# Fold products reordered to alternate the two row halves of the PE array, with per-parity semaphores and a moved PSUM bank for one key block

A Trainium2 kernel in raw Bass, reviewed for correctness before it was run.

## The reference

~~~python
import numpy as np
import jax
import jax.numpy as jnp
def _softmax(x, axis=-1):
    return jax.nn.softmax(x, axis=axis)
def _gelu(x):
    return jax.nn.gelu(x, approximate=True)
def _silu(x):
    return jax.nn.silu(x)
def _sigmoid(x):
    return jax.nn.sigmoid(x)
def _layernorm(x, axis=-1, eps=1e-05):
    m = jnp.mean(x, axis=axis, keepdims=True)
    v = jnp.var(x, axis=axis, keepdims=True)
    return (x - m) / jnp.sqrt(v + eps)
def _scatter_add(tgt, idx, src, axis=0):
    return tgt.at[idx].add(src)
def _segment_sum(src, seg, n):
    return jax.ops.segment_sum(src, seg, n)
kernel_name = 'mk_xattn_ffn_d1_seqx_r4_242909'
def setup_inputs(seed: int=0):
    np.random.seed(seed)
    _w = jnp.asarray
    def _rec_inputs():
        import jax
        import jax.numpy as jnp
        _rk = jax.random.key(seed)
        x = 7.22e-05 + 1 * jax.random.normal(jax.random.fold_in(_rk, 1), (4, 1024, 256), jnp.float32)
        _lenS = 1024 - jax.random.randint(jax.random.fold_in(_rk, 7), (4,), 0, max(1, 1024 // 4) + 1, jnp.int32)
        _lenS2 = 77 - jax.random.randint(jax.random.fold_in(_rk, 8), (4,), 0, max(1, 77 // 4) + 1, jnp.int32)
        _ctx_1024P = jax.random.normal(jax.random.fold_in(_rk, 11), (4, 16, 256), jnp.float32)
        _ctx_1024c = jax.random.dirichlet(jax.random.fold_in(_rk, 511), 0.3 * jnp.ones((16,), jnp.float32), (4, 77))
        _ctx_1024t = jnp.einsum('bsk,bkd->bsd', _ctx_1024c, _ctx_1024P)
        _ctx_1024t = _ctx_1024t * jax.lax.rsqrt(jnp.mean(jnp.square(_ctx_1024t)) + 1e-12) * 0.953939
        ctx_1024 = 4.13588e-05 + 0.999923 * (_ctx_1024t + 0.3 * jax.random.normal(jax.random.fold_in(_rk, 611), (4, 77, 256), jnp.float32))
        fside_1x16xSxS2_0 = 8.74812e-05 + 1.00005 * jax.random.normal(jax.random.fold_in(_rk, 12), (1, 16, 1024, 77), jnp.float32)
        _validS = jnp.arange(1024)[None, :] < _lenS[:, None]
        _validS2 = jnp.arange(77)[None, :] < _lenS2[:, None]
        _causal = jnp.tril(jnp.ones((1024, 1024), dtype=bool))
        mask_Bx1x1xS2_ff0 = jnp.where(jnp.ones((4, 1, 1, 77), dtype=bool), 0.0, -1000000000.0).astype(jnp.float32)
        return (x, ctx_1024, fside_1x16xSxS2_0, mask_Bx1x1xS2_ff0)
    x, ctx_1024, fside_1x16xSxS2_0, mask_Bx1x1xS2_ff0 = _rec_inputs()
    def _L0_xattn_setup():
        import jax, jax.numpy as jnp
        import numpy as np
        HIDDEN = 256
        NUM_HEADS = 16
        HEAD_DIM = 64
        key = jax.random.key(seed)
        ks = jax.random.split(key, 8)
        B, Sq, Skv = (4, 512, 512)
        scale = 1.0 / np.sqrt(HIDDEN)
        inp = {'q_hidden_states': jax.random.normal(ks[0], (B, Sq, HIDDEN), jnp.float32), 'kv_hidden_states': jax.random.normal(ks[1], (B, Skv, HIDDEN), jnp.float32), 'attention_bias': jax.random.normal(ks[2], (1, NUM_HEADS, Sq, Skv), jnp.float32), 'attention_mask': jnp.zeros((B, 1, 1, Skv), jnp.float32), 'Wq': jax.random.normal(ks[3], (HIDDEN, NUM_HEADS * HEAD_DIM), jnp.float32) * scale, 'Wk': jax.random.normal(ks[4], (HIDDEN, NUM_HEADS * HEAD_DIM), jnp.float32) * scale, 'Wv': jax.random.normal(ks[5], (HIDDEN, NUM_HEADS * HEAD_DIM), jnp.float32) * scale, 'Wo': jax.random.normal(ks[6], (NUM_HEADS * HEAD_DIM, HIDDEN), jnp.float32) * scale}
        return inp
    _L0_xattn_all = _L0_xattn_setup()
    _L0_xattn_in = {k: v for k, v in _L0_xattn_all.items() if k in ('Wq', 'Wk', 'Wv', 'Wo')}
    del _L0_xattn_all
    def _L0_ffn_setup():
        import jax, jax.numpy as jnp
        import numpy as np
        import math
        BETA = 0.9
        THRESHOLD = 1.0
        NUM_STEPS = 5
        ALPHA = 2.0
        @jax.custom_vjp
        def spike_fn(u):
            return (u > 0).astype(u.dtype)
        def _spike_fwd(u):
            return (spike_fn(u), u)
        def _spike_bwd(u, g):
            s = jnp.pi / 2.0 * ALPHA * u
            return (g * (ALPHA / 2.0) / (1.0 + s * s),)
        spike_fn.defvjp(_spike_fwd, _spike_bwd)
        key = jax.random.key(seed)
        k1, k2, k3 = jax.random.split(key, 3)
        n_embd = 256
        x = jax.random.normal(k1, (4, 512, n_embd), dtype=jnp.float32)
        W_fc = jax.random.normal(k2, (4 * n_embd, n_embd), dtype=jnp.float32) / math.sqrt(n_embd)
        W_proj = jax.random.normal(k3, (n_embd, 4 * n_embd), dtype=jnp.float32) / math.sqrt(4 * n_embd)
        return {'x': x, 'W_fc': W_fc, 'W_proj': W_proj}
    _L0_ffn_all = _L0_ffn_setup()
    _L0_ffn_in = {k: v for k, v in _L0_ffn_all.items() if k in ('W_fc', 'W_proj')}
    del _L0_ffn_all
    return {'x': x, 'ctx_1024': ctx_1024, 'fside_1x16xSxS2_0': fside_1x16xSxS2_0, 'mask_Bx1x1xS2_ff0': mask_Bx1x1xS2_ff0, 'L0_xattn_Wq': _L0_xattn_in['Wq'], 'L0_xattn_Wk': _L0_xattn_in['Wk'], 'L0_xattn_Wv': _L0_xattn_in['Wv'], 'L0_xattn_Wo': _L0_xattn_in['Wo'], 'L0_ffn_W_fc': _L0_ffn_in['W_fc'], 'L0_ffn_W_proj': _L0_ffn_in['W_proj']}
def reference(x, ctx_1024, fside_1x16xSxS2_0, mask_Bx1x1xS2_ff0, L0_xattn_Wq, L0_xattn_Wk, L0_xattn_Wv, L0_xattn_Wo, L0_ffn_W_fc, L0_ffn_W_proj):
    import jax
    import jax.numpy as jnp
    def _L0_xattn_ref(q_hidden_states, kv_hidden_states, attention_bias, attention_mask, Wq, Wk, Wv, Wo):
        import jax, jax.numpy as jnp
        import numpy as np
        HIDDEN = 256
        NUM_HEADS = 16
        HEAD_DIM = 64
        B, Sq, D = q_hidden_states.shape
        Skv = kv_hidden_states.shape[1]
        H, Dh = (NUM_HEADS, HEAD_DIM)
        q = (q_hidden_states @ Wq).reshape(B, Sq, H, Dh)
        k = (kv_hidden_states @ Wk).reshape(B, Skv, H, Dh)
        v = (kv_hidden_states @ Wv).reshape(B, Skv, H, Dh)
        bias = attention_bias + attention_mask
        scores = jnp.einsum('bqhd,bkhd->bhqk', q, k) + bias
        probs = jax.nn.softmax(scores, axis=-1)
        attn = jnp.einsum('bhqk,bkhd->bqhd', probs, v)
        attn = attn.reshape(B, Sq, H * Dh)
        return attn @ Wo
    def _L0_ffn_ref(x, W_fc, W_proj):
        import jax, jax.numpy as jnp
        import numpy as np
        import math
        BETA = 0.9
        THRESHOLD = 1.0
        NUM_STEPS = 5
        ALPHA = 2.0
        @jax.custom_vjp
        def spike_fn(u):
            return (u > 0).astype(u.dtype)
        def _spike_fwd(u):
            return (spike_fn(u), u)
        def _spike_bwd(u, g):
            s = jnp.pi / 2.0 * ALPHA * u
            return (g * (ALPHA / 2.0) / (1.0 + s * s),)
        spike_fn.defvjp(_spike_fwd, _spike_bwd)
        h = jnp.square(jax.nn.relu(jnp.einsum('bsd,fd->bsf', x, W_fc)))
        y = jnp.einsum('bsf,df->bsd', h, W_proj)
        def step(mem, _):
            reset = jax.lax.stop_gradient(spike_fn(mem - THRESHOLD))
            mem_new = BETA * mem + y - reset * THRESHOLD
            spk = spike_fn(mem_new - THRESHOLD)
            return (mem_new, spk)
        mem0 = jnp.zeros_like(y)
        _, spks = jax.lax.scan(step, mem0, None, length=NUM_STEPS)
        return jnp.sum(spks, axis=0) / NUM_STEPS
    x = x + _L0_xattn_ref(_layernorm(x, axis=-1), ctx_1024, fside_1x16xSxS2_0, mask_Bx1x1xS2_ff0, L0_xattn_Wq, L0_xattn_Wk, L0_xattn_Wv, L0_xattn_Wo)
    x = x + _L0_ffn_ref(_layernorm(x, axis=-1), L0_ffn_W_fc, L0_ffn_W_proj)
    return x
_drawn_inputs = setup_inputs
def setup_inputs(seed=0):
    import zlib
    import numpy as np
    out = dict(_drawn_inputs(seed))
    spreads = {}
    factors = {}
    for name, (base, spread) in spreads.items():
        noise = np.random.default_rng([zlib.crc32(name.encode()), seed]).standard_normal(out[name].shape)
        drawn = base * np.exp(spread * noise) if base else spread * noise
        out[name] = jnp.asarray(drawn.astype(out[name].dtype))
    for name, factor in factors.items():
        out[name] = (out[name] * factor).astype(out[name].dtype)
    return out
~~~

## The kernel before

This version passed the check below.

Parts that the change does not touch are left out, as marked.

~~~python
from contextlib import ExitStack
import numpy as np
import concourse.bass as bass
from concourse import mybir
ALU = mybir.AluOpType
ACT = mybir.ActivationFunctionType
F32 = mybir.dt.float32
F32R = mybir.dt.float32r
AX_X = mybir.AxisListType.X
P = 128
B, SEQ, D = 4, 1024, 256
H, DH, KV = 16, 64, 77
F = 1024
HK = H * KV
DC = D // P
FC = F // P
PAIRS = B // 2 * SEQ // P
HALF = PAIRS // 2
HP = H * DH // P
CHUNKS = -(-HK // P)
LAST = HK - (CHUNKS - 1) * P
BANK = 512
EPS = 1e-5
BETA, THRESHOLD, NUM_STEPS = 0.9, 1.0, 5
SCORE_COLS = [(c, min(c + BANK, HK)) for c in range(0, HK, BANK)]
CHUNK_GROUPS = [range(c, min(c + 4, CHUNKS)) for c in range(0, CHUNKS, 4)]
PER_BANK = BANK // (2 * KV)
HEAD_GROUPS = [range(i, min(i + PER_BANK, HP)) for i in range(0, HP, PER_BANK)]
FOLD_STEPS = [(c, r, heads) for c in range(DC) for r in range(2) for heads in HEAD_GROUPS]
WK_HALVES = [slice(0, HP // 2 * P), slice(HP // 2 * P, HP * P)]
FOLDS, PER_CHUNK = len(FOLD_STEPS), len(FOLD_STEPS) // DC
PASSES = [(0, 0), (0, 1), (1, 0)]
def spike_count(y):
    one, beta = np.float32(THRESHOLD), np.float32(BETA)
    mem, count = np.float32(0), 0
    for _ in range(NUM_STEPS):
        reset = np.float32(mem - one > 0)
        mem = beta * mem + y - reset * one
        count += int(mem - one > 0)
    return count
def spike_thresholds():
    found = []
    for count in range(1, NUM_STEPS + 1):
        below, above = (int(np.float32(v).view(np.int32)) for v in (0.125, 2.0))
        while above - below > 1:
            middle = (below + above) // 2
            if spike_count(np.int32(middle).view(np.float32)) >= count:
                above = middle
            else:
                below = middle
        found.append(float(np.int32(below).view(np.float32)))
    return found
def build(nc, x, ctxT, bias, mask, wqT, wk, wv, wo, wfcT, wpT, out):
    theta = spike_thresholds()
    with ExitStack() as ctx:
        def sb(name, shape, dt=F32):
            return ctx.enter_context(nc.sbuf_tensor(name, shape, dt))
        def psum(name, cols):
            return ctx.enter_context(nc.psum_tensor(name, [P, cols], F32))
        def sem(name):
            return ctx.enter_context(nc.semaphore(name))
# ... lines 62 to 64 left out
        wait_slot = sb("wait_slot", [P, 1])
        a_hl = sb("a_hl", [P, 2, 2, DC, HK], F32R)
        vw_hl = sb("vw_hl", [P, 2, 2, CHUNKS, D], F32R)
        wfc_hl = sb("wfc_hl", [P, 2, DC, F], F32R)
        wp_hl = sb("wp_hl", [P, 2, FC, D], F32R)
        wqT_sb = sb("wqT_sb", [P, HP, D])
        wo_sb = sb("wo_sb", [P, HP, D])
        kT1 = sb("kT1", [P, HP, 2 * KV])
        vT1 = sb("vT1", [P, HP, 2 * KV])
        bias_sb = sb("bias_sb", [P, HK])
        mask_sb = sb("mask_sb", [P, B, KV])
        x_in = sb("x_in", [P, 2, D])
        s_ab = [sb("s_a", [P, HK]), sb("s_b", [P, HK])]
        xn = sb("xn", [P, 2, D])
        xT_hl = sb("xT_hl", [P, 2, DC, 2 * P], F32R)
        head_max = sb("head_max", [P, 2, H])
        head_sum = sb("head_sum", [P, 2, H])
# ... lines 82 to 86 left out
        with ExitStack() as early:
            def tmp(name, shape):
                return early.enter_context(nc.sbuf_tensor(name, shape, F32))
            wkv_sb = tmp("wkv_sb", [P, 2, DC, H * DH])
            ctxT_sb = tmp("ctxT_sb", [P, DC, B * KV])
            kT0 = tmp("kT0", [P, HP, 2 * KV])
            vT0 = tmp("vT0", [P, HP, 2 * KV])
            wfc_raw = tmp("wfc_raw", [P, DC, F])
            wp_raw = tmp("wp_raw", [P, FC, D])
        pT_hl = sb("pT_hl", [P, 2, CHUNKS * P], F32R)
        hT_hl = sb("hT_hl", [P, 2, FC, 2 * P], F32R)
        x2T_hl = sb("x2T_hl", [P, 2, DC, 2 * P], F32R)
        relu_sb = sb("relu_sb", [P, 2, BANK])
        x_res = sb("x_res", [P, 2, D])
        x1 = sb("x1", [P, 2, D])
        x1_old = sb("x1_old", [P, 2, D])
        spikes = sb("spikes", [P, 2, D])
        kT, vT = [kT0, kT1], [vT0, vT1]
        vw_stage = wkv_sb[:, :, :, :].rearrange("p w c n -> p (w c n)")[:, 0:2 * HK]
        ps_fold = psum("ps_fold", 4 * BANK)
        ps_s, ps_x = ps_fold[:, 0:3 * BANK], ps_fold[:, 3 * BANK:4 * BANK]
        ps_t = [psum("ps_t0", BANK), psum("ps_t1", BANK)]
        ps_o = psum("ps_o", BANK)
        ps_y = psum("ps_y", BANK)
        v_banks = [ps_t[0][:, :], ps_t[1][:, :], ps_o[:, :], ps_y[:, :]]
        k_banks = [ps_s[:, 0:BANK], ps_s[:, BANK:2 * BANK], ps_s[:, 2 * BANK:3 * BANK]] + v_banks + [ps_x[:, :]]
        ctx_loaded, wv_loaded = sem("ctx_loaded"), sem("wv_loaded")
        wk_loaded = [sem("wk_loaded_0"), sem("wk_loaded_1")]
        wqT_loaded, wo_loaded, mask_loaded = sem("wqT_loaded"), sem("wo_loaded"), sem("mask_loaded")
        wfc_loaded, wp_loaded = sem("wfc_loaded"), sem("wp_loaded")
        blank_ready, ident_ready, power_ready = sem("blank_ready"), sem("ident_ready"), sem("power_ready")
        kv_psum = sem("kv_psum")
        kv_even = sem("kv_even")
        kv_odd = sem("kv_odd")
        fold_psum = sem("fold_psum")
        a_hi_done = sem("a_hi_done")
        a_split = sem("a_split")
        vw_even = sem("vw_even")
        vw_odd = sem("vw_odd")
        vw_psum = sem("vw_psum")
        vw_hi_done = sem("vw_hi_done")
        vw_split = sem("vw_split")
        w_hi_done = sem("w_hi_done")
        w_split = sem("w_split")
        x_loaded, bias_loaded, res_loaded = sem("x_loaded"), sem("bias_loaded"), sem("res_loaded")
        out_stored = sem("out_stored")
        ln_step = [sem("ln_step_x"), sem("ln_step_x1")]
        ln_var = [sem("ln_var_x"), sem("ln_var_x1")]
        ln_eps = [sem("ln_eps_x"), sem("ln_eps_x1")]
        ln_scale = [sem("ln_scale_x"), sem("ln_scale_x1")]
        xn_ready, x2n_ready = sem("xn_ready"), sem("x2n_ready")
        xT_psum, x2T_psum = sem("xT_psum"), sem("x2T_psum")
        xT_hi, x2T_hi = sem("xT_hi"), sem("x2T_hi")
        xT_split, x2T_split = sem("xT_split"), sem("x2T_split")
        scores_psum = sem("scores_psum")
        masked = sem("masked")
        biased = sem("biased")
        max_ready = sem("max_ready")
        shifted = sem("shifted")
# ... lines 146 to 167 left out
        def f32(ap):
            return ap.bitcast(F32)
        def fold_bank(n):
            return ps_fold[:, n % 4 * BANK:n % 4 * BANK + BANK]
        def in_bank(n):
            heads = FOLD_STEPS[n][2]
            return fold_bank(n)[:, 0:len(heads) * 2 * KV].rearrange("p (i b k) -> p b i k", b=2, k=KV)
        def in_heads(ap, n):
            _, r, heads = FOLD_STEPS[n]
            return ap.rearrange("p b (i r k) -> p r b i k", r=2, k=KV)[:, r, :, heads.start:heads.stop, :]
        def chunks(bank, group):
            return bank[:, 0:len(group) * P].rearrange("p (n q) -> p n q", q=P)
        def per_head(ap):
            return ap.rearrange("p (h k) -> p h k", k=KV)
        def stages(j):
            if not isinstance(j, int):
                return True, True, True, True
            return j < PAIRS, 0 <= j - 1 < PAIRS, 0 <= j - 2 < PAIRS, 0 <= j - 3 < PAIRS
        def waits_for_x1(j):
            return isinstance(j, int) and j == 2
        def follows_fold(j):
            return isinstance(j, int) and j % HALF == 1
        @block.sync
        def _(sp):
            sp.dma_start(x_in[:, :, :], x[0]).then_inc(x_loaded, 16)
            sp.dma_start(ctxT_sb[:, :, :], ctxT.rearrange("(c p) n -> p c n", p=P)).then_inc(ctx_loaded, 16)
            for loaded, cols in zip(wk_loaded, WK_HALVES):
                sp.dma_start(wkv_sb[:, 0, :, cols], wk[:, cols].rearrange("(c p) n -> p c n", p=P))\
                    .then_inc(loaded, 16)
            sp.dma_start(wqT_sb[:, :, :], wqT.rearrange("(c p) n -> p c n", p=P)).then_inc(wqT_loaded, 16)
            sp.dma_start(mask_sb[:, :, :], mask.partition_broadcast(P)).then_inc(mask_loaded, 16)
            sp.dma_start(bias_sb[:, :], bias[0]).then_inc(bias_loaded, 16)
            sp.dma_start(wkv_sb[:, 1, :, :], wv.rearrange("(c p) n -> p c n", p=P)).then_inc(wv_loaded, 16)
            sp.dma_start(wo_sb[:, :, :], wo.rearrange("(c p) n -> p c n", p=P)).then_inc(wo_loaded, 16)
            sp.dma_start(wfc_raw[:, :, :], wfcT.rearrange("(c p) n -> p c n", p=P)).then_inc(wfc_loaded, 16)
            sp.dma_start(wp_raw[:, :, :], wpT.rearrange("(c p) n -> p c n", p=P)).then_inc(wp_loaded, 16)
# ... lines 204 to 209 left out
            def load_residual(p):
                wait(sp, x1_ready, 2 * p)
                if isinstance(p, int) and p == 0:
                    sp.wait_ge(w_split, 2)
                sp.dma_start(x_res[:, :, :], x[p]).then_inc(res_loaded, 16)
# ... lines 215 to 231 left out
            with sp.Fori(4, HALF) as j:
                step(j, j)
            step(HALF, 0)
            with sp.Fori(HALF + 1, PAIRS - 1) as j:
                step(j, j - HALF)
            step(PAIRS - 1, HALF - 1)
            step(PAIRS, None)
            step(PAIRS + 1, None)
            step(PAIRS + 2, None)
            sp.wait_ge(out_stored, 16 * PAIRS)
        @block.tensor
        def _(pe):
            def product(dst, lhs, rhs, first, last):
                for n, (i, k) in enumerate(PASSES):
                    ins = nc.tensor.matmul(dst, lhs(i), rhs(k), start=first and n == 0,
                                           stop=last and n == len(PASSES) - 1)
                return ins
            def key_values(w, banks, first, blocks):
                for n in blocks:
                    if w == 0 and n in (0, HP // 2):
                        pe.wait_ge(wk_loaded[n // (HP // 2)], 16)
                    if n >= len(banks):
                        before = first + n - len(banks)
                        pe.wait_ge(kv_odd if before % 2 else kv_even, before // 2 + 1)
                    elif w == 0 and n == HP - 1:
                        pe.wait_ge(xT_split, 1)
                    for c in range(DC):
                        ins = nc.tensor.matmul(banks[n % len(banks)][:, 0:B * KV], wkv_sb[:, w, c, n * P:n * P + P],
                                               ctxT_sb[:, c, :], start=c == 0, stop=c == DC - 1)
                    ins.then_inc(kv_psum, 1)
            def wait_key_values(n, first):
                if n < len(HEAD_GROUPS):
                    blocks = first + HEAD_GROUPS[n].stop
                    pe.wait_ge(kv_even, (blocks + 1) // 2)
                    pe.wait_ge(kv_odd, blocks // 2)
            def fold_product(n, left, right):
                c, r, heads = FOLD_STEPS[n]
                rows = slice(r * DH, r * DH + DH)
                for i, pair in enumerate(heads):
                    ins = nc.tensor.matmul(fold_bank(n)[:, i * 2 * KV:(i + 1) * 2 * KV],
                                           left[rows, pair, c * P:c * P + P], right[rows, pair, :],
                                           start=True, stop=True)
                ins.then_inc(fold_psum, 1)
            def fold_a(s):
                if s == 0:
                    pe.wait_ge(wqT_loaded, 16)
                else:
                    pe.wait_ge(biased, 2 * HALF)
                    pe.wait_ge(xT_split, HALF + 1)
                for n in range(FOLDS):
                    if s == 0:
                        wait_key_values(n, 0)
                    if n >= 4:
                        pe.wait_ge(a_split, s * FOLDS + n - 3)
                    fold_product(n, wqT_sb, kT[s])
            def turn_vw(s, dc):
                staged = (s * FOLDS + (dc + 1) * PER_CHUNK) // 2
                pe.wait_ge(vw_even, staged)
                pe.wait_ge(vw_odd, staged)
                for b in range(2):
                    for g, group in enumerate(CHUNK_GROUPS):
                        n = len(CHUNK_GROUPS) * ((2 * s + dc) * 2 + b) + g
                        wait(pe, vw_split, n - 2)
                        for c in group:
                            w = P if c < CHUNKS - 1 else LAST
                            at = b * HK + c * P
                            ins = nc.tensor.transpose(v_banks[g][0:w, c % 4 * P:c % 4 * P + P],
                                                      vw_stage[:, at:at + w], ident[:, :])
                        ins.then_inc(vw_psum, 1)
            def fold_vw(s):
                if s == 0:
                    pe.wait_ge(wo_loaded, 16)
                def products(steps):
                    for n in steps:
                        if s == 0:
                            wait_key_values(n, HP)
                        if n == 0:
                            pe.wait_ge(biased, 2 * s * HALF + 2)
                        elif n == 3:
                            pe.wait_ge(xT_split, s * HALF + 2)
                        elif n >= 4:
                            pe.wait_ge(vw_odd if n % 2 else vw_even, (s * FOLDS + n - 4) // 2 + 1)
                        fold_product(n, wo_sb, vT[s])
                products(range(PER_CHUNK + 4))
                if s == 1:
                    pe.wait_ge(relu_done, 4 * (HALF - 1))
                    pe.wait_ge(pT_split, 6 * HALF)
                    pe.wait_ge(x1_ready, 2 * HALF)
                turn_vw(s, 0)
                products(range(PER_CHUNK + 4, FOLDS))
                pe.wait_ge(vw_even, (s * FOLDS + 8) // 2 + 1)
                scores(s * HALF + 1, 0, 0)
                turn_vw(s, 1)
                scores(s * HALF + 1, 0, 1)
                scores(s * HALF + 1, 0, 2)
            def turn_x(dst_ready):
                for c in range(DC):
                    for t in range(2):
                        at = c * 2 * P + t * P
                        ins = nc.tensor.transpose(ps_x[:, at:at + P], xn[:, t, c * P:c * P + P], ident[:, :])
                ins.then_inc(dst_ready, 1)
            def turn_x_in(j):
                pe.wait_ge(xn_ready, j + 1)
                if isinstance(j, int) and j == 0:
                    pe.wait_ge(ident_ready, 1)
                if not isinstance(j, int) or j >= 3:
                    pe.wait_ge(x2T_split, j - 2)
                elif j:
                    pe.wait_ge(xT_split, j)
                turn_x(xT_psum)
            def turn_x1(m):
                pe.wait_ge(x2n_ready, m + 1)
                if isinstance(m, int):
                    pe.wait_ge(xT_split, min(m + 3, PAIRS))
                else:
                    pe.wait_ge(xT_split, m + 3)
                turn_x(x2T_psum)
            def scores(j, t, n):
# ... lines 350 to 352 left out
                lo, hi = SCORE_COLS[n]
                for c in range(DC):
                    ins = product(ps_s[:, lo:hi], lambda i: xT_hl[:, i, c, t * P:t * P + P],
                                  lambda k: a_hl[:, k, t, c, lo:hi], c == 0, c == DC - 1)
                if n == len(SCORE_COLS) - 1:
                    ins.then_inc(scores_psum, 1)
            def turn_probs(p, t, g, bank):
                if g == 0:
                    pe.wait_ge(probs_ready, 2 * p + t + 1)
                for c in CHUNK_GROUPS[g]:
                    w = P if c < CHUNKS - 1 else LAST
                    ins = nc.tensor.transpose(ps_t[bank][0:w, c % 4 * P:c % 4 * P + P],
                                              s_ab[t][:, c * P:c * P + w], ident[:, :])
                ins.then_inc(pT_psum, 1)
            def values(p, t):
                wait(pe, x1_ready, 2 * p + t)
                for g, group in enumerate(CHUNK_GROUPS):
                    pe.wait_ge(pT_split, 6 * p + 3 * t + g + 1)
                    for c in group:
                        k = P if c < CHUNKS - 1 else LAST
                        ins = product(ps_o[:, t * D:t * D + D], lambda i: pT_hl[0:k, i, c * P:c * P + P],
                                      lambda i: vw_hl[0:k, i, t, c, :], c == 0, c == CHUNKS - 1)
                ins.then_inc(attn_psum, 1)
            def ffn_up(m, u, bank):
                if u == 0:
                    pe.wait_ge(x2T_split, m + 1)
                    if isinstance(m, int) and m == 0:
                        pe.wait_ge(w_split, 2)
                for f in (2 * u, 2 * u + 1):
                    for c in range(DC):
                        ins = product(ps_t[bank][:, f % 2 * 2 * P:f % 2 * 2 * P + 2 * P],
                                      lambda i: wfc_hl[:, i, c, f * P:f * P + P],
                                      lambda k: x2T_hl[:, k, c, :], c == 0, c == DC - 1)
                ins.then_inc(h_psum, 1)
            def ffn_down(m):
                wait(pe, out_ready, m)
                for t in range(2):
                    for f in range(FC):
                        if t == 0 and f % 2 == 0:
                            pe.wait_ge(h_split, 4 * m + f // 2 + 1)
                        ins = product(ps_y[:, t * D:t * D + D], lambda i: hT_hl[:, i, f, t * P:t * P + P],
                                      lambda k: wp_hl[:, k, f, :], f == 0, f == FC - 1)
                ins.then_inc(y_psum, 1)
            def step(j):
                score, value, ffn, _ = stages(j)
                p, m = j - 1, j - 2
                if ffn and not waits_for_x1(j):
                    turn_x1(m)
                if value:
                    if follows_fold(j):
                        pe.wait_ge(vw_split, 4 * len(CHUNK_GROUPS) * (p // HALF + 1))
                    if not isinstance(j, int) or m > 0:
                        wait(pe, relu_done, 4 * m)
                    wait(pe, pT_split, 6 * p)
                    turn_probs(p, 0, 0, 0)
                    turn_probs(p, 0, 1, 1)
                if score and not follows_fold(j):
                    scores(j, 0, 0)
                if waits_for_x1(j):
                    turn_x1(m)
                if value:
                    pe.wait_ge(pT_split, 6 * p + 1)
                    turn_probs(p, 0, 2, 0)
                if score and not follows_fold(j):
                    scores(j, 0, 1)
                    scores(j, 0, 2)
                if ffn:
                    if value:
                        pe.wait_ge(pT_split, 6 * p + 2)
                    else:
                        pe.wait_ge(relu_done, 4 * m)
                    ffn_up(m, 0, 1)
# ... lines 425 to 447 left out
                if ffn:
                    if value:
                        pe.wait_ge(pT_split, 6 * p + 5)
                    else:
                        pe.wait_ge(relu_done, 4 * m + 2)
                    ffn_up(m, 2, 0)
                if not isinstance(j, int) or j + 1 < PAIRS:
                    turn_x_in(j + 1)
                if ffn:
                    if value:
                        pe.wait_ge(pT_split, 6 * p + 6)
                    else:
                        pe.wait_ge(relu_done, 4 * m + 1)
                    ffn_up(m, 3, 1)
# ... lines 462 to 465 left out
            def step_1():
                pe.wait_ge(vw_split, 4 * len(CHUNK_GROUPS))
                turn_probs(0, 0, 0, 0)
                turn_probs(0, 0, 1, 1)
# ... lines 470 to 481 left out
            def loops():
# ... lines 483 to 487 left out
                fold_a(1)
                pe.wait_ge(a_split, 2 * FOLDS)
                step(HALF)
                fold_vw(1)
# ... lines 492 to 497 left out
            turn_x_in(0)
            pe.wait_ge(ctx_loaded, 16)
            key_values(0, k_banks, 0, range(HP))
            fold_a(0)
            pe.wait_ge(wv_loaded, 16)
            key_values(1, v_banks, HP, range(0, 2))
            pe.wait_ge(a_split, FOLDS)
            for n in range(len(SCORE_COLS)):
                scores(0, 0, n)
            key_values(1, v_banks, HP, range(2, 4))
            for n in range(len(SCORE_COLS)):
                scores(0, 1, n)
            turn_x_in(1)
            key_values(1, v_banks, HP, range(4, HP))
            fold_vw(0)
            loops()
        @block.scalar
        def _(act):
            def copy(dst, src):
                return nc.scalar.activation(dst, src, ACT.Copy)
            def fold_a(s):
                if s == 1:
                    act.wait_ge(scores_psum, 2 * HALF)
                for n, (c, _, _) in enumerate(FOLD_STEPS):
                    act.wait_ge(fold_psum, 2 * s * FOLDS + n + 1)
                    copy(in_heads(a_hl[:, 0, :, c, :], n), in_bank(n)).then_inc(a_hi_done, 1)
            def fold_vw(s):
                if s == 0:
                    act.wait_ge(kv_psum, 2 * HP)
                else:
                    act.wait_ge(attn_psum, 2 * HALF)
                for dc in range(DC):
                    for n in range(dc * PER_CHUNK, (dc + 1) * PER_CHUNK, 2):
                        act.wait_ge(fold_psum, (2 * s + 1) * FOLDS + n + 1)
                        copy(in_heads(vw_stage.rearrange("p (b n) -> p b n", b=2), n), in_bank(n))\
                            .then_inc(vw_even, 1)
                    for b in range(2):
                        for g, group in enumerate(CHUNK_GROUPS):
                            act.wait_ge(vw_psum, len(CHUNK_GROUPS) * ((2 * s + dc) * 2 + b) + g + 1)
                            copy(vw_hl[:, 0, b, group.start:group.stop, dc * P:dc * P + P],
                                 chunks(v_banks[g], group)).then_inc(vw_hi_done, 1)
            def turn_hi(dst, wait_psum, count, done):
                act.wait_ge(wait_psum, count)
                copy(dst, ps_x[:, :].rearrange("p (c q) -> p c q", c=DC)).then_inc(done, 1)
            def x_hi(j):
                wait(act, scores_psum, 2 * j)
                turn_hi(xT_hl[:, 0, :, :], xT_psum, j + 1, xT_hi)
            def x1_hi(m):
                wait(act, h_psum, 4 * m)
                turn_hi(x2T_hl[:, 0, :, :], x2T_psum, m + 1, x2T_hi)
            def probs_hi(p, t, g, bank):
                n = 6 * p + 3 * t + g
                if g == 0:
                    wait(act, attn_psum, 2 * p + t)
                act.wait_ge(pT_psum, n + 1)
                w = len(CHUNK_GROUPS[g]) * P
                copy(pT_hl[:, 0, g * BANK:g * BANK + w], ps_t[bank][:, 0:w]).then_inc(pT_hi, 1)
            def keep_x1(m):
                act.wait_ge(x1_ready, 2 * m + 2)
                wait(act, out_ready, m)
                copy(x1_old[:, :, :], x1[:, :, :]).then_inc(x1_copied, 1)
            def exponent(j, t):
                act.wait_ge(shifted, 2 * j + t + 1)
                nc.scalar.activation(s_ab[t][:, :], s_ab[t][:, :], ACT.Exp).then_inc(exp_done, 1)
            def relu(m, u, bank):
                n = 4 * m + u
                wait(act, h_split, 4 * m + max(u - 1, 0))
                act.wait_ge(h_psum, n + 1)
                nc.scalar.activation(relu_sb[:, u % 2, :], ps_t[bank][:, :], ACT.Relu).then_inc(relu_done, 1)
            def hidden_hi(m, u):
                act.wait_ge(relu_done, 4 * m + u + 1)
                r = relu_sb[:, u % 2, :]
                nc.scalar.activation(r, r, ACT.Square).then_inc(squared, 1)
                wait(act, y_psum, m)
                act.wait_ge(squared, 4 * m + u + 1)
                copy(hT_hl[:, 0, 2 * u:2 * u + 2, :],
                     relu_sb[:, u % 2, :].rearrange("p (f q) -> p f q", f=2)).then_inc(h_hi, 1)
            def step(j):
                score, value, ffn, _ = stages(j)
                p, m = j - 1, j - 2
                if ffn and not waits_for_x1(j):
                    x1_hi(m)
                if value:
# ... lines 581 to 608 left out
                if score:
                    exponent(j, 1)
            def keys_values(out, banks, first, blocks):
                for n in blocks:
                    act.wait_ge(kv_psum, first + n + 1)
                    for s in range(2):
                        ins = copy(out[s][:, n, :], banks[n % len(banks)][:, s * 2 * KV:(s + 1) * 2 * KV])
                    ins.then_inc(kv_odd, 1)
            x_hi(0)
            keys_values(kT, k_banks, 0, range(1, HP, 2))
            fold_a(0)
            keys_values(vT, v_banks, HP, range(1, 2))
            act.wait_ge(wfc_loaded, 16)
            copy(wfc_hl[:, 0, :, :], wfc_raw[:, :, :]).then_inc(w_hi_done, 1)
            keys_values(vT, v_banks, HP, range(3, 4))
            act.wait_ge(wp_loaded, 16)
            copy(wp_hl[:, 0, :, :], wp_raw[:, :, :]).then_inc(w_hi_done, 1)
            x_hi(1)
            keys_values(vT, v_banks, HP, range(5, HP, 2))
            exponent(0, 0)
            fold_vw(0)
            exponent(0, 1)
            act.wait_ge(w_split, 2)
            step(1)
            step(2)
            step(3)
            with act.Fori(4, HALF) as j:
                step(j)
            fold_a(1)
            step(HALF)
            fold_vw(1)
            with act.Fori(HALF + 1, PAIRS - 1) as j:
                step(j)
            step(PAIRS - 1)
            step(PAIRS)
            step(PAIRS + 1)
        @block.vector
        def _(dve):
            def subtract(dst, a, b):
                return nc.vector.tensor_tensor(dst, a, b, ALU.subtract)
            def fold_a(s):
                for n, (c, _, _) in enumerate(FOLD_STEPS):
                    dve.wait_ge(a_hi_done, s * FOLDS + n + 1)
                    subtract(in_heads(a_hl[:, 1, :, c, :], n), in_bank(n),
                             f32(in_heads(a_hl[:, 0, :, c, :], n))).then_inc(a_split, 1)
            def fold_vw(s):
                if s == 0:
                    dve.wait_ge(kv_psum, 2 * HP)
                else:
                    dve.wait_ge(attn_psum, 2 * HALF)
                for dc in range(DC):
                    for n in range(dc * PER_CHUNK + 1, (dc + 1) * PER_CHUNK, 2):
                        dve.wait_ge(fold_psum, (2 * s + 1) * FOLDS + n + 1)
                        nc.vector.tensor_copy(in_heads(vw_stage.rearrange("p (b n) -> p b n", b=2), n), in_bank(n))\
                            .then_inc(vw_odd, 1)
                    for b in range(2):
                        for g, group in enumerate(CHUNK_GROUPS):
                            dve.wait_ge(vw_hi_done, len(CHUNK_GROUPS) * ((2 * s + dc) * 2 + b) + g + 1)
                            at = (b, slice(group.start, group.stop), slice(dc * P, dc * P + P))
                            subtract(vw_hl[:, 1, *at], chunks(v_banks[g], group), f32(vw_hl[:, 0, *at]))\
                                .then_inc(vw_split, 1)
            def turn_lo(hl, hi_done, count, done):
                dve.wait_ge(hi_done, count)
                subtract(hl[:, 1, :, :], ps_x[:, :].rearrange("p (c q) -> p c q", c=DC),
                         f32(hl[:, 0, :, :])).then_inc(done, 1)
            def layer_stats(which, src, j):
                for t in range(2):
                    ins = nc.vector.bn_stats(ln_stats[:, which, t, :], src[:, t, :])
                    ins.then_inc(ln_step[which], 1)
                dve.wait_ge(ln_step[which], 2 * j + 2)
                nc.vector.memset(wait_slot[:, :], 0.0)
                for t in range(2):
                    ins = nc.vector.bn_aggr(ln_mv[:, which, t, :], ln_stats[:, which, t, :])
                ins.then_inc(ln_var[which], 1)
            def layer_apply(which, src, j, done):
                dve.wait_ge(ln_scale[which], j + 1)
                dve.wait_ge(ln_var[which], j + 1)
                for t in range(2):
                    ins = nc.vector.tensor_scalar(xn[:, t, :], src[:, t, :], ln_mv[:, which, t, 0:1],
                                                  ln_rstd[:, which, t:t + 1], ALU.subtract, ALU.mult)
                ins.then_inc(done, 1)
            def x_stats(j):
                dve.wait_ge(x_loaded, 16 * (j + 1))
                layer_stats(0, x_in, j)
            def x_apply(j):
                if not isinstance(j, int) or j >= 3:
                    dve.wait_ge(x2T_psum, j - 2)
                elif j:
                    dve.wait_ge(xT_psum, j)
                layer_apply(0, x_in, j, xn_ready)
# ... lines 699 to 701 left out
            def x1_apply(p):
                if isinstance(p, int):
                    dve.wait_ge(xT_psum, min(p + 3, PAIRS))
                else:
                    dve.wait_ge(xT_psum, p + 3)
                layer_apply(1, x1, p, x2n_ready)
            def add_bias(j, t):
                dve.wait_ge(scores_psum, 2 * j + t + 1)
                dve.wait_ge(masked, 2 * j + t + 1)
                nc.vector.tensor_tensor(s_ab[t][:, :], ps_s[:, 0:HK], s_ab[t][:, :], ALU.add)\
                    .then_inc(biased, 1)
                dve.wait_ge(biased, 2 * j + t + 1)
# ... lines 714 to 721 left out
            def probs_lo(p, t, g, bank):
                dve.wait_ge(pT_hi, 6 * p + 3 * t + g + 1)
                w = len(CHUNK_GROUPS[g]) * P
                at = slice(g * BANK, g * BANK + w)
                subtract(pT_hl[:, 1, at], ps_t[bank][:, 0:w], f32(pT_hl[:, 0, at])).then_inc(pT_split, 1)
            def residual(p, t):
# ... lines 728 to 733 left out
            def hidden_lo(m, u):
                dve.wait_ge(h_hi, 4 * m + u + 1)
                subtract(hT_hl[:, 1, 2 * u:2 * u + 2, :], relu_sb[:, u % 2, :].rearrange("p (f q) -> p f q", f=2),
                         f32(hT_hl[:, 0, 2 * u:2 * u + 2, :])).then_inc(h_split, 1)
            def count_spikes(k, first, last):
                flat = spikes[:, :, :].rearrange("p t d -> p (t d)")
                if first == 0:
                    dve.wait_ge(y_psum, k + 1)
                    wait(dve, out_stored, 16 * k)
                    nc.vector.tensor_scalar(flat, ps_y[:, :], theta[0], None, ALU.is_gt).then_inc(spike_step, 1)
                for n in range(max(first, 1), last + 1):
                    dve.wait_ge(spike_step, NUM_STEPS * k + n)
                    nc.vector.scalar_tensor_tensor(out=flat, in0=ps_y[:, :], scalar=theta[n], in1=flat,
# ... lines 747 to 754 left out
            def step(j):
                score, value, ffn, spike = stages(j)
                p, m, k = j - 1, j - 2, j - 3
                more = not isinstance(j, int) or j + 1 < PAIRS
                if ffn and not waits_for_x1(j):
                    turn_lo(x2T_hl, x2T_hi, m + 1, x2T_split)
                if value:
# ... lines 762 to 802 left out
            def step_1():
# ... lines 804 to 819 left out
                sums(1, 1)
            def keys_values(out, banks, first, blocks):
                for n in blocks:
                    dve.wait_ge(kv_psum, first + n + 1)
                    for s in range(2):
                        ins = nc.vector.tensor_copy(out[s][:, n, :],
                                                    banks[n % len(banks)][:, s * 2 * KV:(s + 1) * 2 * KV])
                    ins.then_inc(kv_even, 1)
            x_stats(0)
            x_apply(0)
# ... lines 830 to 935 left out
def kernel(x, ctx_1024, fside_1x16xSxS2_0, mask_Bx1x1xS2_ff0, L0_xattn_Wq, L0_xattn_Wk, L0_xattn_Wv,
# ... lines 937 to 957 left out
    for name, a in host.items():
        arrays[f"in_{name}"] = _np.ascontiguousarray(a)
        args[name] = nc.dram_tensor(f"in_{name}", a.shape, _mybir.dt.from_np(a.dtype), kind="ExternalInput").ap()
    args["out"] = nc.dram_tensor("out_0", (PAIRS, P, 2, D), F32, kind="ExternalOutput").ap()
# ... lines 962 to 966 left out
~~~

## The change

The fold of the projection weights with keys and values uses 64-row matmuls, one set per half of the array's rows. The change issues the two halves alternately, so that neighbouring matmuls sit in different row groups, write different PSUM banks and can overlap. Fold steps are reordered so that even steps are the lower half and odd steps the upper half, and each parity gets its own completion semaphore. The key block that borrows the `ps_x` bank is moved earlier, so that the second pair of steps finds that bank drained.

~~~diff
--- before.py
+++ after.py
@@ -25,9 +25,9 @@
 SCORE_COLS = [(c, min(c + BANK, HK)) for c in range(0, HK, BANK)]
 CHUNK_GROUPS = [range(c, min(c + 4, CHUNKS)) for c in range(0, CHUNKS, 4)]
 PER_BANK = BANK // (2 * KV)
 HEAD_GROUPS = [range(i, min(i + PER_BANK, HP)) for i in range(0, HP, PER_BANK)]
-FOLD_STEPS = [(c, r, heads) for c in range(DC) for r in range(2) for heads in HEAD_GROUPS]
+FOLD_STEPS = [(c, r, heads) for c in range(DC) for heads in HEAD_GROUPS for r in range(2)]
 WK_HALVES = [slice(0, HP // 2 * P), slice(HP // 2 * P, HP * P)]
 FOLDS, PER_CHUNK = len(FOLD_STEPS), len(FOLD_STEPS) // DC
 PASSES = [(0, 0), (0, 1), (1, 0)]
 def spike_count(y):
@@ -108,18 +108,21 @@
         ps_t = [psum("ps_t0", BANK), psum("ps_t1", BANK)]
         ps_o = psum("ps_o", BANK)
         ps_y = psum("ps_y", BANK)
         v_banks = [ps_t[0][:, :], ps_t[1][:, :], ps_o[:, :], ps_y[:, :]]
-        k_banks = [ps_s[:, 0:BANK], ps_s[:, BANK:2 * BANK], ps_s[:, 2 * BANK:3 * BANK]] + v_banks + [ps_x[:, :]]
+        k_banks = [ps_s[:, 0:BANK], ps_s[:, BANK:2 * BANK], ps_s[:, 2 * BANK:3 * BANK]] + v_banks
+        x_block = HEAD_GROUPS[1].stop - 1
+        k_banks.insert(x_block, ps_x[:, :])
         ctx_loaded, wv_loaded = sem("ctx_loaded"), sem("wv_loaded")
         wk_loaded = [sem("wk_loaded_0"), sem("wk_loaded_1")]
         wqT_loaded, wo_loaded, mask_loaded = sem("wqT_loaded"), sem("wo_loaded"), sem("mask_loaded")
         wfc_loaded, wp_loaded = sem("wfc_loaded"), sem("wp_loaded")
         blank_ready, ident_ready, power_ready = sem("blank_ready"), sem("ident_ready"), sem("power_ready")
         kv_psum = sem("kv_psum")
         kv_even = sem("kv_even")
         kv_odd = sem("kv_odd")
-        fold_psum = sem("fold_psum")
+        fold_even = sem("fold_even")
+        fold_odd = sem("fold_odd")
         a_hi_done = sem("a_hi_done")
         a_split = sem("a_split")
         vw_even = sem("vw_even")
         vw_odd = sem("vw_odd")
@@ -252,39 +255,41 @@
                         pe.wait_ge(wk_loaded[n // (HP // 2)], 16)
                     if n >= len(banks):
                         before = first + n - len(banks)
                         pe.wait_ge(kv_odd if before % 2 else kv_even, before // 2 + 1)
-                    elif w == 0 and n == HP - 1:
+                    elif w == 0 and n == x_block:
                         pe.wait_ge(xT_split, 1)
                     for c in range(DC):
                         ins = nc.tensor.matmul(banks[n % len(banks)][:, 0:B * KV], wkv_sb[:, w, c, n * P:n * P + P],
                                                ctxT_sb[:, c, :], start=c == 0, stop=c == DC - 1)
                     ins.then_inc(kv_psum, 1)
             def wait_key_values(n, first):
-                if n < len(HEAD_GROUPS):
-                    blocks = first + HEAD_GROUPS[n].stop
+                if n < 2 * len(HEAD_GROUPS):
+                    blocks = first + HEAD_GROUPS[n // 2].stop
                     pe.wait_ge(kv_even, (blocks + 1) // 2)
                     pe.wait_ge(kv_odd, blocks // 2)
-            def fold_product(n, left, right):
-                c, r, heads = FOLD_STEPS[n]
-                rows = slice(r * DH, r * DH + DH)
+            def fold_products(n, left, right):
+                c, _, heads = FOLD_STEPS[n]
                 for i, pair in enumerate(heads):
-                    ins = nc.tensor.matmul(fold_bank(n)[:, i * 2 * KV:(i + 1) * 2 * KV],
-                                           left[rows, pair, c * P:c * P + P], right[rows, pair, :],
-                                           start=True, stop=True)
-                ins.then_inc(fold_psum, 1)
+                    for r in range(2):
+                        rows = slice(r * DH, r * DH + DH)
+                        ins = nc.tensor.matmul(fold_bank(n + r)[:, i * 2 * KV:(i + 1) * 2 * KV],
+                                               left[rows, pair, c * P:c * P + P], right[rows, pair, :],
+                                               start=True, stop=True)
+                        if i == len(heads) - 1:
+                            ins.then_inc(fold_even if r == 0 else fold_odd, 1)
             def fold_a(s):
                 if s == 0:
                     pe.wait_ge(wqT_loaded, 16)
                 else:
                     pe.wait_ge(biased, 2 * HALF)
                     pe.wait_ge(xT_split, HALF + 1)
-                for n in range(FOLDS):
+                for n in range(0, FOLDS, 2):
                     if s == 0:
                         wait_key_values(n, 0)
                     if n >= 4:
-                        pe.wait_ge(a_split, s * FOLDS + n - 3)
-                    fold_product(n, wqT_sb, kT[s])
+                        pe.wait_ge(a_split, s * FOLDS + n - 2)
+                    fold_products(n, wqT_sb, kT[s])
             def turn_vw(s, dc):
                 staged = (s * FOLDS + (dc + 1) * PER_CHUNK) // 2
                 pe.wait_ge(vw_even, staged)
                 pe.wait_ge(vw_odd, staged)
@@ -306,20 +311,21 @@
                         if s == 0:
                             wait_key_values(n, HP)
                         if n == 0:
                             pe.wait_ge(biased, 2 * s * HALF + 2)
-                        elif n == 3:
+                        elif n == 2:
                             pe.wait_ge(xT_split, s * HALF + 2)
-                        elif n >= 4:
-                            pe.wait_ge(vw_odd if n % 2 else vw_even, (s * FOLDS + n - 4) // 2 + 1)
-                        fold_product(n, wo_sb, vT[s])
-                products(range(PER_CHUNK + 4))
+                        else:
+                            pe.wait_ge(vw_even, (s * FOLDS + n - 4) // 2 + 1)
+                            pe.wait_ge(vw_odd, (s * FOLDS + n - 4) // 2 + 1)
+                        fold_products(n, wo_sb, vT[s])
+                products(range(0, PER_CHUNK + 4, 2))
                 if s == 1:
                     pe.wait_ge(relu_done, 4 * (HALF - 1))
                     pe.wait_ge(pT_split, 6 * HALF)
                     pe.wait_ge(x1_ready, 2 * HALF)
                 turn_vw(s, 0)
-                products(range(PER_CHUNK + 4, FOLDS))
+                products(range(PER_CHUNK + 4, FOLDS, 2))
                 pe.wait_ge(vw_even, (s * FOLDS + 8) // 2 + 1)
                 scores(s * HALF + 1, 0, 0)
                 turn_vw(s, 1)
                 scores(s * HALF + 1, 0, 1)
@@ -518,18 +524,18 @@
             def fold_a(s):
                 if s == 1:
                     act.wait_ge(scores_psum, 2 * HALF)
                 for n, (c, _, _) in enumerate(FOLD_STEPS):
-                    act.wait_ge(fold_psum, 2 * s * FOLDS + n + 1)
+                    act.wait_ge(fold_odd if n % 2 else fold_even, s * FOLDS + n // 2 + 1)
                     copy(in_heads(a_hl[:, 0, :, c, :], n), in_bank(n)).then_inc(a_hi_done, 1)
             def fold_vw(s):
                 if s == 0:
                     act.wait_ge(kv_psum, 2 * HP)
                 else:
                     act.wait_ge(attn_psum, 2 * HALF)
                 for dc in range(DC):
                     for n in range(dc * PER_CHUNK, (dc + 1) * PER_CHUNK, 2):
-                        act.wait_ge(fold_psum, (2 * s + 1) * FOLDS + n + 1)
+                        act.wait_ge(fold_even, (2 * s + 1) * FOLDS // 2 + n // 2 + 1)
                         copy(in_heads(vw_stage.rearrange("p (b n) -> p b n", b=2), n), in_bank(n))\
                             .then_inc(vw_even, 1)
                     for b in range(2):
                         for g, group in enumerate(CHUNK_GROUPS):
@@ -657,9 +663,9 @@
                 else:
                     dve.wait_ge(attn_psum, 2 * HALF)
                 for dc in range(DC):
                     for n in range(dc * PER_CHUNK + 1, (dc + 1) * PER_CHUNK, 2):
-                        dve.wait_ge(fold_psum, (2 * s + 1) * FOLDS + n + 1)
+                        dve.wait_ge(fold_odd, (2 * s + 1) * FOLDS // 2 + n // 2 + 1)
                         nc.vector.tensor_copy(in_heads(vw_stage.rearrange("p (b n) -> p b n", b=2), n), in_bank(n))\
                             .then_inc(vw_odd, 1)
                     for b in range(2):
                         for g, group in enumerate(CHUNK_GROUPS):
~~~

## The check

The check is the build for the chip, then a run in the instruction-level simulator with its race detector on. The run must end, and the outputs must be finite and agree with the reference within bounds. The ways it can end:

A. it passes
B. a data race: two accesses to the same memory (SBUF, PSUM or DRAM) that nothing orders, a PSUM bank conflict among them
C. a semaphore race: a wait that different increments can meet, or an increment or clear that is not ordered with a wait and can change what the wait sees
D. deadlock or hang: instructions wait on each other for ever, whether the build finds the cycle, the simulator stops, or the run times out
E. NaN or inf turns up in an output or on the way
F. wrong values: finite, but they differ from the reference by more than the check allows
G. a read of memory that was never written or still holds another tile's data, or an access out of bounds
H. the build refuses the kernel: no space, an operand or instruction that the hardware rules do not allow, or a check of the builder such as low-precision accumulation
I. the chip stops the program with an error

## The review, before the run

Sizes: HP=8, PER_BANK=3, HEAD_GROUPS stops 3, 6, 8, FOLDS=12, PER_CHUNK=6. The new step index is n = 6c + 2g + r, so parity equals r. The tuple is still `(c, r, heads)`, so `in_bank` and `in_heads` describe what `fold_products` writes into `fold_bank(n + r)`: same c, same heads, matching r.

**Two row halves in flight.** For even n the pair uses banks 0,1 or 2,3, never one bank. The Trainium skill's PSUM page says different row tiles must not write one bank at the same time. At the seam between pairs, bank 1 is followed by 2 and bank 3 by 0. Safe.

**fold_even / fold_odd counts.** Each fold pass adds 6 to each semaphore, in the order a(0), vw(0), a(1), vw(1), so the bases are 0, 6, 12, 18.
- ScalarE `fold_a` waits `s * FOLDS + n // 2 + 1`, with bases 0 and 12.
- `fold_vw` on ScalarE and VectorE waits `(2 * s + 1) * FOLDS // 2 + n // 2 + 1`, with bases 6 and 18.
- Each semaphore is raised only by matmuls of one row group, so no wait can be met by the other half's increment.

**Bank reuse in fold_a.** Pair n overwrites steps n-4 and n-3. `a_split >= s * FOLDS + n - 2` counts both, after the ScalarE read and the VectorE subtract. For s=1, `biased` and `xT_split` are still waited before the first pair.

**Bank reuse in fold_vw.**
- n=0 (banks 0,1) follows `biased`.
- n=2 (banks 2 and `ps_x`) follows `xT_split >= s * HALF + 2`.
- n>=4 waits both `vw_even` and `vw_odd` at `(s * FOLDS + n - 4) // 2 + 1`. That is 1 at n=4, 3 at n=8 and 4 at n=10 for s=0, with 6 more for s=1.
- The split remains steps 0–9, `turn_vw(s, 0)`, steps 10–11. `staged` is 3 then 6, which matches three even and three odd steps per chunk.
- Score bank 0 is rewritten after `vw_even` 5 (or 11), which is step 8 and is even. Banks 1 and 2 are rewritten after `turn_vw(s, 1)` has waited for all steps.

**Key blocks.** `x_block` is 5, giving banks s0,s1,s2,t0,t1,x,o,y, and both evacuating engines index the same list. Pair 0 waits `kv_even` 2 and `kv_odd` 1, so blocks 0–2 are out. Pair 2 waits 3 and 3, so block 5 has left `ps_x`. Pair 4 waits 4 and 4, so all eight blocks are out before the value blocks reuse t0,t1,o,y. The value-side waits become 6/5, 7/7 and 8/8, also right.

**Staging overlap.** ScalarE now writes the r=0 heads of `vw_stage` and VectorE the r=1 heads, in interleaved columns that do not meet. The earlier order also had unordered interleaved writes, such as steps 0 and 3. Chunk 1 overwrites the stage only after `vw_psum` or `vw_hi_done` covers chunk 0's transposes.

**Aliased early buffers.** `vT0` and `kT0` share space with later tensors. Every fold matmul is covered by an evacuation that is waited for before those tensors are written.

**Deadlock.** The coarser pair waits need only steps already issued. The `xT_split` wait moved from step 3 to step 2 of `fold_vw`. VectorE's `fold_vw` is one block that includes step 3, so its `turn_lo` for that tile already had to come first.

**Least trusted place.** `elif w == 0 and n == x_block` makes block 5 wait for `xT_split`, where block 7 did before. If VectorE evacuated key block 6 before its first `turn_lo`, this would lock. Those VectorE lines are not shown. ScalarE runs `x_hi(0)` before any key block, and `x_apply(0)` comes first on VectorE, so `turn_lo` very likely follows directly. A leftover `fold_psum` in hidden lines would stop the build, but every visible use is converted.

Numerics are unchanged: the products and splits are the same, in another order. The change takes one extra semaphore.

A 0.85, B 0.03, C 0.03, D 0.05, E 0.00, F 0.01, G 0.01, H 0.02, I 0.00

Forecast: A.

## The result

The version passed the check.

## An earlier try

An earlier version of this change failed with a data race:

~~~text
PsumBankConflict: PSUM bank conflict (core 0): Activation READ(ps_fold) and the earlier PE WRITE(ps_fold) both use PSUM bank 3, partitions 0-31, and nothing orders them: the earlier instruction is PE instruction #30 and engine Activation is only synchronized with PE instructions through #20. Two engines may not access one 2048-byte PSUM bank within the same 32-partition quadrant at the same time, reads included and whether or not their bytes overlap (here partitions 0-127 on PE and 0-127 on Activation): the bank is one single-ported RAM per partition and the hardware does not arbitrate. On trn2 the NEFF runs to completion and NRT reports TRAINIUM_NC_ERROR_TYPE_PSUM_COLLISION (NRT_EXEC_COMPLETED_WITH_ERR, code 1004), a colliding read can return corrupted data and a colliding Activation or DVE write is mostly dropped; measured for every pairing of a PE write, an Activation read or write and a DVE read or write in one block, clean across quadrants and across banks. Order the two with a semaphore wait, or put them on different banks. (neuron-cc's scheduler fences such pairs, in a pass concourse does not run; Tile serializes the accesses to each PSUM bank.)
[cut]
~~~

From that version to this one:

~~~diff
--- before.py
+++ after.py
@@ -103,19 +103,21 @@
         spikes = sb("spikes", [P, 2, D])
         kT, vT = [kT0, kT1], [vT0, vT1]
         vw_stage = wkv_sb[:, :, :, :].rearrange("p w c n -> p (w c n)")[:, 0:2 * HK]
         ps_fold = psum("ps_fold", 4 * BANK)
         ps_s, ps_x = ps_fold[:, 0:3 * BANK], ps_fold[:, 3 * BANK:4 * BANK]
         ps_t = [psum("ps_t0", BANK), psum("ps_t1", BANK)]
         ps_o = psum("ps_o", BANK)
         ps_y = psum("ps_y", BANK)
         v_banks = [ps_t[0][:, :], ps_t[1][:, :], ps_o[:, :], ps_y[:, :]]
-        k_banks = [ps_s[:, 0:BANK], ps_s[:, BANK:2 * BANK], ps_s[:, 2 * BANK:3 * BANK]] + v_banks + [ps_x[:, :]]
+        k_banks = [ps_s[:, 0:BANK], ps_s[:, BANK:2 * BANK], ps_s[:, 2 * BANK:3 * BANK]] + v_banks
+        x_block = HEAD_GROUPS[1].stop - 1
+        k_banks.insert(x_block, ps_x[:, :])
         ctx_loaded, wv_loaded = sem("ctx_loaded"), sem("wv_loaded")
         wk_loaded = [sem("wk_loaded_0"), sem("wk_loaded_1")]
         wqT_loaded, wo_loaded, mask_loaded = sem("wqT_loaded"), sem("wo_loaded"), sem("mask_loaded")
         wfc_loaded, wp_loaded = sem("wfc_loaded"), sem("wp_loaded")
         blank_ready, ident_ready, power_ready = sem("blank_ready"), sem("ident_ready"), sem("power_ready")
         kv_psum = sem("kv_psum")
         kv_even = sem("kv_even")
         kv_odd = sem("kv_odd")
         fold_even = sem("fold_even")
@@ -248,19 +250,19 @@
                                            stop=last and n == len(PASSES) - 1)
                 return ins
             def key_values(w, banks, first, blocks):
                 for n in blocks:
                     if w == 0 and n in (0, HP // 2):
                         pe.wait_ge(wk_loaded[n // (HP // 2)], 16)
                     if n >= len(banks):
                         before = first + n - len(banks)
                         pe.wait_ge(kv_odd if before % 2 else kv_even, before // 2 + 1)
-                    elif w == 0 and n == HP - 1:
+                    elif w == 0 and n == x_block:
                         pe.wait_ge(xT_split, 1)
                     for c in range(DC):
                         ins = nc.tensor.matmul(banks[n % len(banks)][:, 0:B * KV], wkv_sb[:, w, c, n * P:n * P + P],
                                                ctxT_sb[:, c, :], start=c == 0, stop=c == DC - 1)
                     ins.then_inc(kv_psum, 1)
             def wait_key_values(n, first):
                 if n < 2 * len(HEAD_GROUPS):
                     blocks = first + HEAD_GROUPS[n // 2].stop
                     pe.wait_ge(kv_even, (blocks + 1) // 2)
~~~

## Why

The riskiest place is bank 3 of `ps_fold`, which is `ps_x`, at the first pass of `fold_a`. It holds the x transposes first, then one key block, then fold step 3. Every hand-over needs a wait.

**Why the bank had to move.** The new order puts both row halves of a head group next to each other. Steps 2 and 3 are therefore issued as one pair, into banks 2 and 3. That pair runs `wait_key_values(2, 0)`, which uses `HEAD_GROUPS[1].stop` = 6. It waits for `kv_even` 3 and `kv_odd` 3, so only blocks 0–5 are known to be copied out. Before the change, step 2 belonged to the last head group and waited for all eight blocks, so step 3 found bank 3 free whichever block used it.

**The earlier try.** It had the pairs but left `ps_x` last in `k_banks`, so block 7 sat in bank 3. Block 7 is odd, so ScalarE copies it out as the fourth `kv_odd`, and the pair waits for three. The tool reported "Activation READ(ps_fold) and the earlier PE WRITE(ps_fold) both use PSUM bank 3".

The numbers fit if transposes and matmuls are counted from 1 and waits are not:
- #1–4 are the x transposes.
- #5–20 are the sixteen key matmuls. #20 ends block 7, which is what ScalarE waits for before reading it.
- #21–26 are pair 0.
- #27–32 are pair 2, alternating banks 2 and 3. #30 is its second write to bank 3.

**The fix.** `x_block = HEAD_GROUPS[1].stop - 1` is 5, and `k_banks.insert(x_block, ps_x[:, :])` gives s0, s1, s2, t0, t1, x, o, y. Block 5 is the third odd block, so `kv_odd >= 3` covers its copy. Block 2, in bank 2, is covered by `kv_even >= 3`. Blocks 6 and 7 move to `ps_o` and `ps_y`. Pair 4 waits for all eight blocks, and it comes before the value blocks write `v_banks`. The guard for the x transposes moved along with the bank: `elif w == 0 and n == x_block` waits for `xT_split`. Left at `HP - 1`, it would have let block 5 overwrite `ps_x` with nothing ordering it after VectorE's `turn_lo` (not run).

**Later bank reuse.** Pair n overwrites steps n-4 and n-3. `a_split >= s * FOLDS + n - 2` is 2 at n=4 for s=0, which covers both. The old `n - 3` would be 1 and leave bank 1 unordered with step 1's readers (not run).

In `fold_vw` the even and odd steps are drained by different engines, so the pair waits for both `vw_even` and `vw_odd`. The `xT_split` wait moved from `n == 3` to `n == 2`. With a stride of 2, `n == 3` would never be reached. Pair 2 would then fall into the `else` with a wait value of 0 for s=0, and of 6 for s=1, which the first pass has already met (not run).

**Semaphore counts.** Each fold pass adds 6 to `fold_even` and 6 to `fold_odd`, in the order a(0), vw(0), a(1), vw(1). The bases are 0, 6, 12 and 18, which match `s * FOLDS` and `(2 * s + 1) * FOLDS // 2`. `staged` is 3, then 6, then 9, then 12, which matches three steps of each parity per chunk.

**Row halves.** Within a pair the halves write `fold_bank(n)` and `fold_bank(n + 1)`, which differ. Over all fold steps, r=0 uses only banks 0 and 2, and r=1 only banks 1 and 3.

**Not settled.** No run shows whether a single `fold_psum` would have done for the paired order, or whether pairing saves time. The earlier try's printed error covers one conflict only. That the `x_block` move cured it rests on the diff between the two versions, which touches only that bank order and its guard.

## On a chip

The simulator pass does not show that the two 64-row halves really overlap on a chip, nor that the pairing gains time; the skill's TensorE page reports such concurrency for tiles in different row groups, but not for this kernel. The skill's PSUM page says two row tiles must not write one bank at once, and the code keeps the fold halves in different banks.

## The review in hindsight

The forecast was right. The step that decided it was "Pair 2 waits 3 and 3, so block 5 has left `ps_x`". The review wrote out the bank list after the insert and read the wait counts as the blocks already copied out. The same arithmetic on the earlier try's list puts block 7 in bank 3 with a count that stops at block 5, which is the conflict reported there.

It also checked `n - 2`, and worked out the double wait in `fold_vw` and the four semaphore bases with numbers, and each holds.

Its least trusted place, the earlier `xT_split` wait at `x_block`, was a fair one. Asking for VectorE's first `turn_lo` before block 5 instead of block 7 tightens the order, and the review kept 5% for a deadlock. The run ended, so the fear is closed.

## What to carry to other kernels

When steps are reordered or issued in pairs, work out again which physical bank each step now reaches early, and who used that bank last. A wait that covered the bank only because a later group came first can stop covering it. Write a table of bank, previous user, that user's semaphore number and the count actually waited for. A pair needs waits that cover both banks it overwrites, and a guard tied to an index must move with the buffer and stay reachable under the new stride.
